# A change to a kernel

A Trainium2 kernel in Tile. Each change is traced through the code before it is run; then its result is given, and at the end why.

## The inputs

From the reference program:

~~~python
kernel_name = 'mk_recurrent_d2_jaxref_r4_5bc175'
~~~

The reference program's inputs, by name, type and shape:

~~~text
L0_attn_x: float32 [4, 1024, 256]
L0_attn_Wz: float32 [256, 256]
L0_attn_bz: float32 [256]
L0_attn_Wh: float32 [256, 256]
L0_attn_bh: float32 [256]
L0_ffn_gate_weight: float32 [16, 256]
L0_ffn_e_bias: float32 [16]
L0_ffn_gate_proj: float32 [16, 128, 256]
L0_ffn_up_proj: float32 [16, 128, 256]
L0_ffn_down_proj: float32 [16, 256, 128]
L1_attn_theta: float32 [16, 16]
L1_attn_W_c: float32 [256, 256]
L1_attn_b_c: float32 [256]
L1_ffn_router_w: float32 [16, 256]
L1_ffn_correction_bias: float32 [16]
L1_ffn_gate_w: float32 [16, 256, 64]
L1_ffn_up_w: float32 [16, 256, 64]
L1_ffn_down_w: float32 [16, 64, 256]
L1_ffn_shared_gate_w: float32 [512, 256]
L1_ffn_shared_up_w: float32 [512, 256]
L1_ffn_shared_down_w: float32 [256, 512]
~~~

## The kernel

This version passes the check below. Lines that stand in the diff are not repeated here, as marked.

~~~python
from contextlib import ExitStack
import concourse.bass as bass
import concourse.tile as tile
from concourse import mybir
# ... lines 5 to 10 stand in the diff
P = 128
B, S, D = 4, 1024, 256
NT = S // P
KC = D // P
# ... lines 15 to 21 stand in the diff
TWO_PI_ANY = (6.28125, 0.00193500518798828125, 3.0199159819567e-07)
INV_2PI = 0.15915494309189535
MAGIC = 12582912.0
HALF_PI = 1.5707963267948966
@with_exitstack
def two_layer_kernel(
    ctx: ExitStack,
    tc: tile.TileContext,
    x: bass.AP,
    wzh: bass.AP,
# ... lines 32 to 40 stand in the diff
    r1w: bass.AP,
    r1b: bass.AP,
    gu1w: bass.AP,
    d1w: bass.AP,
    gus1w: bass.AP,
    ds1w: bass.AP,
    out: bass.AP,
):
    nc = tc.nc
    const = ctx.enter_context(tc.tile_pool(name="const", bufs=1))
    wpool = ctx.enter_context(tc.tile_pool(name="wpool", bufs=1))
    xpool = ctx.enter_context(tc.tile_pool(name="xpool", bufs=1))
    work = ctx.enter_context(tc.tile_pool(name="work", bufs=2))
    small = ctx.enter_context(tc.tile_pool(name="small", bufs=2))
# ... lines 55 to 86 stand in the diff
    nc.sync.dma_start(out=wc_sb, in_=wc)
    bc_sb = const.tile([P, D], F32, tag="bc", name="bc_sb")
    nc.sync.dma_start(out=bc_sb, in_=bc.partition_broadcast(P))
    r1w_sb = const.tile([P, KC, E], F32, tag="r1w", name="r1w_sb")
    nc.sync.dma_start(out=r1w_sb, in_=r1w)
    r1b_sb = const.tile([P, E], F32, tag="r1b", name="r1b_sb")
    nc.sync.dma_start(out=r1b_sb, in_=r1b.partition_broadcast(P))
    ident = const.tile([P, P], F32, tag="ident", name="ident")
    make_identity(nc, ident)
    sel = const.tile([E, E // 2, 2, P // 2], F32, tag="sel", name="sel")
    nc.gpsimd.memset(sel, 0.0)
    nc.gpsimd.affine_select(
        out=sel,
        in_=sel,
        compare_op=ALU.not_equal,
        fill=1.0,
        base=0,
# ... lines 104 to 119 stand in the diff
        at = src
        for part in parts:
            nc.vector.scalar_tensor_tensor(dst, tmp, -part, at, ALU.mult, ALU.add)
            at = dst
        nc.vector.scalar_tensor_tensor(dst, dst, -1.0, dst, ALU.mult, ALU.max)
    cth_tmp = const.tile([P, KC], F32, tag="cth_tmp", name="cth_tmp")
# ... lines 126 to 154 stand in the diff
                for s in range(NS):
                    nc.tensor.transpose(tp[:, s * P : (s + 1) * P], xn[:, s, kc * P : (kc + 1) * P], ident)
                if kc == 0:
                    nc.vector.tensor_copy(xnT[:, kc, q * TB : (q + 1) * TB], tp)
                else:
# ... lines 160 to 176 stand in the diff
            eq.rearrange(flat), place.rearrange(flat), float(quota), eq.rearrange(flat), ALU.is_le, ALU.mult
        )
        nc.vector.tensor_tensor(gt, gt, eq, ALU.add)
        return gt
    def two_of_four(v, tag):
# ... lines 182 to 249 stand in the diff
        sg = work.tile([P, TB], F32, tag="sg", name="sg", bufs=4)
        nc.scalar.activation(sg, g, AF.Silu)
# ... lines 252 to 264 stand in the diff
                            ps,
                            lhsT=wzh_sb[:, kc, c0 : c0 + P],
                            rhs=xnT[:, kc, cols],
                            start=(kc == 0),
# ... lines 269 to 366 stand in the diff
                        lhsT=projT[:, kc, t * P : (t + 1) * P],
                        rhs=projT[:, kc, cols],
                        start=(kc == 0),
                        stop=(kc == KC - 1),
                    )
                es = work.tile([P, TB], F32, tag="act", name="es", bufs=4)
# ... lines 373 to 385 stand in the diff
                es = score(t)
                if last is not None:
# ... lines 388 to 423 stand in the diff
                return gate_up(s1_sb[:, 0, :, u], s1_sb[:, 1, :, u], xr)
            j -= NSH
            u = slice(j * P, (j + 1) * P)
            wide = bank("tp", 2)
# ... lines 428 to 434 stand in the diff
            h = gate_up(gu1_sb[:, 0, :, u], gu1_sb[:, 1, :, u], xr)
            nc.vector.tensor_tensor(h, h, wide, ALU.mult)
            return h
        def down(j, h):
            w = ds1_sb[:, j, :] if j < NSH else d1_sb[:, j - NSH, :]
            for kc in range(KC):
                nc.tensor.matmul(
                    yT[kc], lhsT=w[:, kc * P : (kc + 1) * P], rhs=h, start=(j == 0), stop=(j == NCH - 1)
                )
        last = None
        for j in range(NCH):
            h = hidden(j)
            if last is not None:
                down(*last)
            last = (j, h)
        down(*last)
        gT = []
        for kc in range(KC):
            g = work.tile([P, TB], F32, tag="sg", name="gT", bufs=4)
            nc.scalar.activation(g, yT[kc], AF.Silu)
            gT.append(g)
        for s0 in range(0, NS, 2):
            tp = bank("tp", 2)
            for s in (s0, s0 + 1):
                for kc in range(KC):
# ... lines 460 to 480 stand in the diff
    L0, L1 = "L0_ffn_", "L1_ffn_"
    gate0, up0, down0 = (i[L0 + n] for n in ("gate_proj", "up_proj", "down_proj"))
    by_channel = lambda w: w.transpose(1, 0, 2).reshape(D, -1)
    return {
        "x": i["L0_attn_x"],
        "wzh": _rows(np.concatenate([i["L0_attn_Wz"].T, i["L0_attn_Wh"].T], axis=1)),
# ... lines 487 to 495 stand in the diff
        "r1w": _rows(i[L1 + "router_w"].T),
        "r1b": i[L1 + "correction_bias"],
        "gu1w": np.stack([_rows(by_channel(i[L1 + n])) for n in ("gate_w", "up_w")], axis=1),
        "d1w": _rows(i[L1 + "down_w"].reshape(-1, D)),
        "gus1w": np.stack([_rows(i[L1 + n].T) for n in ("shared_gate_w", "shared_up_w")], axis=1),
        "ds1w": _rows(i[L1 + "shared_down_w"].T),
    }
def kernel(**inputs):
    import numpy as np
    import concourse.bacc as bacc
    from concourse.bass_utils import run_bass_kernel_spmd
    nc = bacc.Bacc("TRN2", target_bir_lowering=False, num_devices=1)
    arrays, args = {}, []
    for name, a in _laid_out({k: np.asarray(v) for k, v in inputs.items()}, np).items():
        a = np.ascontiguousarray(a)
        arrays[f"in_{name}_dram"] = a
        args.append(
            nc.dram_tensor(f"in_{name}_dram", a.shape, mybir.dt.from_np(a.dtype), kind="ExternalInput").ap()
        )
    args.append(nc.dram_tensor("out_dram", (B, S, D), F32, kind="ExternalOutput").ap())
    with tile.TileContext(nc) as tc:
        two_layer_kernel(tc, *args)
    r = run_bass_kernel_spmd(nc, [arrays], core_ids=[0])
    return r.results[0]["out_dram"]
~~~

## The check

Each version is built for the chip and then run in the instruction-level simulator with its race detector on. The run must end, and the outputs must be finite and agree with the reference within bounds. A version can fail by a data race, a semaphore race, a deadlock, NaN or inf, wrong values, a read of memory that it has not written, or a refusal by the build. The simulator fills memory that was never written with NaN and refuses most reads of bytes that still belong to an earlier tile. Tile gives a tile its slot at its first write; tiles of one tag take their slots in the order in which the code first writes them, while other ready work may be reordered; a deadlock over slots is found when the kernel is built.

## Change 1, to the kernel above

~~~diff
--- before.py
+++ after.py
@@ -5,6 +5,8 @@
 from concourse.masks import make_identity
 from concourse._compat import with_exitstack
 F32 = mybir.dt.float32
+F16 = mybir.dt.float16
+I32 = mybir.dt.int32
 AF = mybir.ActivationFunctionType
 ALU = mybir.AluOpType
 AX = mybir.AxisListType
@@ -15,7 +17,14 @@
 TB = 512
 NQ = S // TB
 NS = TB // P
+XB, RB, YB = 5, 3, 3
 E, G = 16, 4
+TOPK = 4
+GROUPS0 = ((0, 1), (2, 3))
+WE = 3 * D
+def slot_tiles(n):
+    most = n * TOPK // P + E - 1
+    return most + most % 2
 EPS = 1e-5
 BIG = 1e30
 TWO_PI_NORMED = (6.28125, 0.0019353071795864769)
@@ -32,9 +41,7 @@
     b_zh: bass.AP,
     r0w: bass.AP,
     r0b: bass.AP,
-    g0w: bass.AP,
-    u0w: bass.AP,
-    d0w: bass.AP,
+    w0: bass.AP,
     theta: bass.AP,
     wc: bass.AP,
     bc: bass.AP,
@@ -55,32 +62,21 @@
     psum = ctx.enter_context(tc.tile_pool(name="psum", bufs=2, space=bass.MemoryType.PSUM))
     def bank(tag, bufs):
         return psum.tile([P, 512], F32, tag=tag, name=tag, bufs=bufs)
-    xt = []
-    def load_x(b):
-        t = xpool.tile([P, NT, D], F32, tag=f"x{b}", name=f"x{b}")
-        xr = x[b].rearrange("(c p) d -> p c d", p=P)
-        for q in range(NQ):
-            nc.sync.dma_start(out=t[:, q * NS : (q + 1) * NS, :], in_=xr[:, q * NS : (q + 1) * NS, :])
-        xt.append(t)
-    load_x(0)
+    def halves(dram, b):
+        return dram[b].rearrange("(c p) d -> p c d", p=P)
+    def load_half(dram, b, q):
+        t = xpool.tile([P, NS, D], F32, tag="x", name="x_half", bufs=XB)
+        nc.sync.dma_start(out=t, in_=halves(dram, b)[:, q * NS : (q + 1) * NS, :])
+        return t
+    x1 = nc.dram_tensor("x1", (B, S, D), F32).ap()
+    r0w_sb = const.tile([P, KC, E], F32, tag="r0w", name="r0w_sb")
+    nc.sync.dma_start(out=r0w_sb, in_=r0w)
+    r0b_sb = const.tile([P, E], F32, tag="r0b", name="r0b_sb")
+    nc.sync.dma_start(out=r0b_sb, in_=r0b.partition_broadcast(P))
     wzh_sb = const.tile([P, KC, 2 * D], F32, tag="wzh", name="wzh_sb")
     nc.sync.dma_start(out=wzh_sb, in_=wzh)
     bzh_sb = const.tile([P, 2 * KC], F32, tag="bzh", name="bzh_sb")
     nc.sync.dma_start(out=bzh_sb, in_=b_zh)
-    r0w_sb = const.tile([P, KC, E], F32, tag="r0w", name="r0w_sb")
-    nc.sync.dma_start(out=r0w_sb, in_=r0w)
-    r0b_sb = const.tile([P, E], F32, tag="r0b", name="r0b_sb")
-    nc.sync.dma_start(out=r0b_sb, in_=r0b.partition_broadcast(P))
-    g0_sb = wpool.tile([P, KC, E * P], F32, tag="wa", name="g0_sb")
-    u0_sb = wpool.tile([P, KC, E * P], F32, tag="wb", name="u0_sb")
-    d0_sb = wpool.tile([P, E, D], F32, tag="wd", name="d0_sb")
-    for i in range(4):
-        cols = slice(i * 4 * P, (i + 1) * 4 * P)
-        nc.sync.dma_start(out=g0_sb[:, :, cols], in_=g0w[:, :, cols])
-        nc.sync.dma_start(out=u0_sb[:, :, cols], in_=u0w[:, :, cols])
-        nc.sync.dma_start(out=d0_sb[:, i * 4 : (i + 1) * 4, :], in_=d0w[:, i * 4 : (i + 1) * 4, :])
-    for b in range(1, B):
-        load_x(b)
     th_sb = const.tile([P, KC], F32, tag="theta", name="th_sb")
     nc.sync.dma_start(out=th_sb, in_=theta)
     wc_sb = const.tile([P, KC, D], F32, tag="wc", name="wc_sb")
@@ -104,16 +100,40 @@
         pattern=[[-2, E // 2], [-1, 2], [0, P // 2]],
         channel_multiplier=1,
     )
+    NG = max(len(g) for g in GROUPS0) * NT
     runs = {}
     for n in (G, E):
-        m = const.tile([P, NT, n], F32, tag=f"run{n}", name=f"run{n}")
+        m = const.tile([P, NG, n], F32, tag=f"run{n}", name=f"run{n}")
         nc.gpsimd.memset(m, 1.0)
         nc.gpsimd.memset(m[:, :, 0:1], 0.0)
         runs[n] = m
+    starts = {}
+    for n in sorted({len(g) * NT for g in GROUPS0}):
+        m = const.tile([P, E, n], F32, tag=f"start{n}", name=f"start{n}")
+        nc.gpsimd.memset(m, 1.0)
+        nc.gpsimd.memset(m[:, :, 0:1], 0.0)
+        starts[n] = m
+    ones = const.tile([P, P], F32, tag="ones", name="ones")
+    nc.gpsimd.memset(ones, 1.0)
+    before_ = const.tile([P, P], F32, tag="before", name="before_")
+    nc.gpsimd.memset(before_, 1.0)
+    nc.gpsimd.affine_select(
+        out=before_, in_=before_, compare_op=ALU.is_gt, fill=0.0, base=0, pattern=[[1, P]], channel_multiplier=-1
+    )
+    count1 = const.tile([P, P], F32, tag="count1", name="count1")
+    nc.gpsimd.iota(count1, [[1, P]], base=1, channel_multiplier=0, allow_small_or_imprecise_dtypes=True)
+    count0 = const.tile([P, slot_tiles(NG * P)], F32, tag="count0", name="count0")
+    nc.gpsimd.iota(
+        count0, [[1, slot_tiles(NG * P)]], base=0, channel_multiplier=0, allow_small_or_imprecise_dtypes=True
+    )
+    token = const.tile([P, NG], F32, tag="token", name="token")
+    nc.gpsimd.iota(token, [[P, NG]], base=-NG * P // 2, channel_multiplier=1, allow_small_or_imprecise_dtypes=True)
     half_pi = const.tile([P, 1], F32, tag="half_pi", name="half_pi")
     nc.gpsimd.memset(half_pi, HALF_PI)
-    nbz_sb = const.tile([P, KC], F32, tag="nbz", name="nbz_sb")
-    nc.vector.tensor_scalar(nbz_sb, bzh_sb[:, 0:KC], -1.0, None, ALU.mult)
+    hb_sb = const.tile([P, 2 * KC], F32, tag="hb", name="hb_sb")
+    nc.vector.tensor_scalar(hb_sb, bzh_sb, 0.5, None, ALU.mult)
+    b2_sb = const.tile([P, 2 * KC], F32, tag="b2", name="b2_sb")
+    nc.vector.tensor_scalar(b2_sb, bzh_sb, 2.0, None, ALU.mult)
     def cos_reduced(dst, src, tmp, parts):
         nc.vector.tensor_scalar(tmp, src, INV_2PI, MAGIC, ALU.mult, ALU.add)
         nc.vector.tensor_scalar(tmp, tmp, MAGIC, None, ALU.subtract)
@@ -126,29 +146,39 @@
     cth = const.tile([P, KC], F32, tag="cth", name="cth")
     cos_reduced(cth, th_sb, cth_tmp, TWO_PI_ANY)
     nc.scalar.activation(cth, cth, AF.Sin, bias=half_pi, scale=-1.0)
-    def norm_transposed(xb):
-        stats = small.tile([P, NT, 6], F32, tag="stats", name="stats")
-        mv = small.tile([P, NT, 2], F32, tag="mv", name="mv")
-        for c in range(NT):
-            nc.vector.bn_stats(stats[:, c, :], xb[:, c, :])
-            nc.vector.bn_aggr(mv[:, c, :], stats[:, c, :])
-        va = small.tile([P, NT], F32, tag="va", name="va")
+    def norms(halves_):
+        n = len(halves_) * NS
+        mv = small.tile([P, n, 2], F32, tag="mv", name="mv", bufs=1)
+        for i, t in enumerate(halves_):
+            stats = small.tile([P, NS, 6], F32, tag="stats", name="stats")
+            for c in range(NS):
+                nc.vector.bn_stats(stats[:, c, :], t[:, c, :])
+                nc.vector.bn_aggr(mv[:, i * NS + c, :], stats[:, c, :])
+        va = small.tile([P, n], F32, tag="va", name="va", bufs=1)
         nc.vector.tensor_scalar(va, mv[:, :, 1], EPS, None, ALU.add)
-        y = small.tile([P, NT], F32, tag="rstd", name="rstd")
+        y = small.tile([P, n], F32, tag="rstd", name="rstd")
         nc.scalar.activation(y, va, AF.Sqrt)
         nc.vector.reciprocal(y, y)
-        t = small.tile([P, NT], F32, tag="newton", name="newton")
+        t = small.tile([P, n], F32, tag="newton", name="newton", bufs=1)
         nc.vector.tensor_tensor(t, y, y, ALU.mult)
         nc.vector.tensor_tensor(t, t, va, ALU.mult)
         nc.vector.tensor_scalar(t, t, -0.5, 1.5, ALU.mult, ALU.add)
         nc.vector.tensor_tensor(y, y, t, ALU.mult)
-        xnT = work.tile([P, KC, S], F32, tag="xnT", name="xnT")
+        shift = small.tile([P, n], F32, tag="shift", name="shift")
+        nc.vector.scalar_tensor_tensor(shift, mv[:, :, 0], -1.0, y, ALU.mult, ALU.mult)
+        return [(shift[:, i * NS : (i + 1) * NS], y[:, i * NS : (i + 1) * NS]) for i in range(len(halves_))]
+    def norm_transposed(halves_, stat, keep=None):
+        xnT = work.tile([P, KC, S], F32, tag="xnT", name="xnT", bufs=2)
         for q in range(NQ):
-            xn = work.tile([P, NS, D], F32, tag="xn", name="xn")
+            xn = work.tile([P, NS, D], F32, tag="r", name="xn", bufs=RB)
+            shift, rstd = stat[q]
             for s in range(NS):
-                c = q * NS + s
-                nc.vector.tensor_scalar(
-                    xn[:, s, :], xb[:, c, :], mv[:, c, 0:1], y[:, c : c + 1], ALU.subtract, ALU.mult
+                nc.scalar.activation(
+                    xn[:, s, :], halves_[q][:, s, :], AF.Identity, bias=shift[:, s : s + 1], scale=rstd[:, s : s + 1]
+                )
+            if keep is not None:
+                nc.sync.dma_start(
+                    out=keep.rearrange("(c p) d -> p c d", p=P)[:, q * NS : (q + 1) * NS, :], in_=xn
                 )
             for kc in range(KC):
                 tp = bank("tp", 2)
@@ -160,17 +190,18 @@
                     nc.scalar.copy(xnT[:, kc, q * TB : (q + 1) * TB], tp)
         return xnT
     def chosen(v, least, quota, n):
-        shape = [P, NT, n]
+        nt = v.shape[1]
+        shape = [P, nt, n]
         flat = "p t n -> p (t n)"
-        gt = small.tile(shape, F32, tag=f"gt{n}", name=f"gt{n}")
+        gt = small.tile(shape, F32, tag=f"gt{n}", name=f"gt{n}", bufs=1)
         nc.vector.tensor_tensor(gt, v, least.to_broadcast(shape), ALU.is_gt)
-        eq = small.tile(shape, F32, tag=f"eq{n}", name=f"eq{n}")
+        eq = small.tile(shape, F32, tag=f"eq{n}", name=f"eq{n}", bufs=1)
         nc.vector.tensor_tensor(eq, v, least.to_broadcast(shape), ALU.is_equal)
-        above = small.tile([P, NT, 1], F32, tag="above", name="above")
+        above = small.tile([P, nt, 1], F32, tag="above", name="above", bufs=1)
         nc.vector.tensor_reduce(above, gt, AX.X, ALU.add)
-        place = small.tile(shape, F32, tag=f"place{n}", name=f"place{n}")
+        place = small.tile(shape, F32, tag=f"place{n}", name=f"place{n}", bufs=1)
         nc.vector.tensor_tensor_scan(
-            place.rearrange(flat), runs[n].rearrange(flat), eq.rearrange(flat), 0.0, ALU.mult, ALU.add
+            place.rearrange(flat), runs[n][:, 0:nt, :].rearrange(flat), eq.rearrange(flat), 0.0, ALU.mult, ALU.add
         )
         nc.vector.tensor_tensor(place, place, above.to_broadcast(shape), ALU.add)
         nc.vector.scalar_tensor_tensor(
@@ -182,68 +213,170 @@
         m = v.shape[1] // 4
         tt = nc.vector.tensor_tensor
         pair = v.rearrange("p (n two) -> p n two", two=2)
-        hi = small.tile([P, 2 * m], F32, tag=f"hi{tag}", name=f"hi{tag}")
-        lo = small.tile([P, 2 * m], F32, tag=f"lo{tag}", name=f"lo{tag}")
+        hi = small.tile([P, 2 * m], F32, tag=f"hi{tag}", name=f"hi{tag}", bufs=1)
+        lo = small.tile([P, 2 * m], F32, tag=f"lo{tag}", name=f"lo{tag}", bufs=1)
         tt(hi, pair[:, :, 0], pair[:, :, 1], ALU.max)
         tt(lo, pair[:, :, 0], pair[:, :, 1], ALU.min)
         hi2 = hi.rearrange("p (n two) -> p n two", two=2)
         lo2 = lo.rearrange("p (n two) -> p n two", two=2)
-        first = small.tile([P, m], F32, tag=f"first{tag}", name=f"first{tag}")
-        second = small.tile([P, m], F32, tag=f"second{tag}", name=f"second{tag}")
-        rest = small.tile([P, m], F32, tag=f"rest{tag}", name=f"rest{tag}")
+        first = small.tile([P, m], F32, tag=f"first{tag}", name=f"first{tag}", bufs=1)
+        second = small.tile([P, m], F32, tag=f"second{tag}", name=f"second{tag}", bufs=1)
+        rest = small.tile([P, m], F32, tag=f"rest{tag}", name=f"rest{tag}", bufs=1)
         tt(first, hi2[:, :, 0], hi2[:, :, 1], ALU.max)
         tt(second, hi2[:, :, 0], hi2[:, :, 1], ALU.min)
         tt(rest, lo2[:, :, 0], lo2[:, :, 1], ALU.max)
         tt(second, second, rest, ALU.max)
         return first, second
-    def route(xnT, rw, rb, masked_low):
-        shape = [P, NT, E]
+    def route(xnTs, rw, rb, masked_low):
+        nt = len(xnTs) * NT
+        shape = [P, nt, E]
         flat = "p t e -> p (t e)"
         lg = bank("tp", 2)
-        for c in range(NT):
-            for kc in range(KC):
-                nc.tensor.matmul(
-                    lg[:, c * E : (c + 1) * E],
-                    lhsT=xnT[:, kc, c * P : (c + 1) * P],
-                    rhs=rw[:, kc, :],
-                    start=(kc == 0),
-                    stop=(kc == KC - 1),
-                )
+        for i, xnT in enumerate(xnTs):
+            for c in range(NT):
+                at = (i * NT + c) * E
+                for kc in range(KC):
+                    nc.tensor.matmul(
+                        lg[:, at : at + E],
+                        lhsT=xnT[:, kc, c * P : (c + 1) * P],
+                        rhs=rw[:, kc, :],
+                        start=(kc == 0),
+                        stop=(kc == KC - 1),
+                    )
         sc = small.tile(shape, F32, tag="sc", name="sc")
-        nc.scalar.activation(sc.rearrange(flat), lg[:, 0 : NT * E], AF.Sigmoid)
-        sb = small.tile(shape, F32, tag="sb", name="sb")
+        nc.scalar.activation(sc.rearrange(flat), lg[:, 0 : nt * E], AF.Sigmoid)
+        sb = small.tile(shape, F32, tag="sb", name="sb", bufs=1)
         nc.vector.tensor_tensor(sb, sc, rb.unsqueeze(1).to_broadcast(shape), ALU.add)
         first, second = two_of_four(sb.rearrange(flat), "e")
-        gs = small.tile([P, NT, G], F32, tag="gs", name="gs")
+        gs = small.tile([P, nt, G], F32, tag="gs", name="gs", bufs=1)
         gflat = "p t g -> p (t g)"
         nc.vector.tensor_tensor(gs.rearrange(gflat), first, second, ALU.add)
         _, least = two_of_four(gs.rearrange(gflat), "g")
         gm = chosen(gs, least.unsqueeze(2), 2, G)
-        four = [P, NT, G, E // G]
+        four = [P, nt, G, E // G]
         grouped = "p t (g k) -> p t g k"
         nc.vector.tensor_tensor(
             sb.rearrange(grouped, g=G), sb.rearrange(grouped, g=G), gm.unsqueeze(3).to_broadcast(four), ALU.mult
         )
         if masked_low:
-            pen = small.tile([P, NT, G], F32, tag="pen", name="pen")
+            pen = small.tile([P, nt, G], F32, tag="pen", name="pen", bufs=1)
             nc.vector.tensor_scalar(pen, gm, BIG, -BIG, ALU.mult, ALU.add)
             nc.vector.tensor_tensor(
                 sb.rearrange(grouped, g=G), sb.rearrange(grouped, g=G), pen.unsqueeze(3).to_broadcast(four), ALU.add
             )
-        top = small.tile([P, NT, 8], F32, tag="top", name="top")
-        for c in range(NT):
+        top = small.tile([P, nt, 8], F32, tag="top", name="top", bufs=1)
+        for c in range(nt):
             nc.vector.max(top[:, c, :], sb[:, c, :])
         em = chosen(sb, top[:, :, 3:4], 4, E)
-        comb = small.tile(shape, F32, tag="comb", name="comb", bufs=3)
-        nc.vector.tensor_tensor(comb, sc, em, ALU.mult)
-        den = small.tile([P, NT, 1], F32, tag="cden", name="cden")
+        nc.vector.tensor_tensor(sc, sc, em, ALU.mult)
+        return em, sc
+    def normalized(comb):
+        nt = comb.shape[1]
+        den = small.tile([P, nt, 1], F32, tag="cden", name="cden", bufs=1)
         nc.vector.tensor_reduce(den, comb, AX.X, ALU.add)
         nc.vector.tensor_scalar(den, den, 1e-20, None, ALU.add)
         nc.vector.reciprocal(den, den)
-        nc.vector.tensor_tensor(comb, comb, den.to_broadcast(shape), ALU.mult)
+        nc.vector.tensor_tensor(comb, comb, den.to_broadcast([P, nt, E]), ALU.mult)
         return comb
+    def places(em, g):
+        nt = em.shape[1]
+        ns = slot_tiles(nt * P)
+        shape = [P, nt, E]
+        flat = "p t e -> p (t e)"
+        inside = bank("tp", 2)
+        nc.tensor.matmul(inside[:, 0 : nt * E], lhsT=before_, rhs=em.rearrange(flat), start=True, stop=True)
+        total = bank("tp", 2)
+        nc.tensor.matmul(total[:, 0 : nt * E], lhsT=ones, rhs=em.rearrange(flat), start=True, stop=True)
+        in_tile = total[:, 0 : nt * E].rearrange("p (t e) -> p t e", e=E)
+        tot = small.tile([P, E, nt], F32, tag=f"eq{E}", name="tot", bufs=1)
+        nc.vector.tensor_copy(tot.rearrange("p e t -> p t e"), in_tile)
+        upto = small.tile([P, E, nt], F32, tag=f"place{E}", name="upto", bufs=1)
+        nc.vector.tensor_tensor_scan(
+            upto.rearrange("p e t -> p (e t)"),
+            starts[nt].rearrange("p e t -> p (e t)"),
+            tot.rearrange("p e t -> p (e t)"),
+            0.0,
+            ALU.mult,
+            ALU.add,
+        )
+        tiles = small.tile([P, E], F32, tag="tiles", name="tiles", bufs=1)
+        nc.vector.tensor_scalar(tiles, upto[:, :, nt - 1], 1.0 / P, 0.5 - 0.5 / P, ALU.mult, ALU.add)
+        nc.vector.tensor_scalar(tiles, tiles, MAGIC, None, ALU.add)
+        nc.vector.tensor_scalar(tiles, tiles, MAGIC, None, ALU.subtract)
+        last = small.tile([P, E], F32, tag=f"last{g}", name="last", bufs=1)
+        nc.vector.tensor_tensor_scan(last, ones[:, 0:E], tiles, 0.0, ALU.mult, ALU.add)
+        base = small.tile([P, E, 1], F32, tag="base", name="base", bufs=1)
+        nc.vector.tensor_tensor(base[:, :, 0], last, tiles, ALU.subtract)
+        nc.vector.tensor_scalar(base, base, float(P), 1.0, ALU.mult, ALU.add)
+        nc.vector.tensor_tensor(upto, upto, tot, ALU.subtract)
+        nc.vector.tensor_tensor(upto, upto, base.to_broadcast([P, E, nt]), ALU.add)
+        pos = small.tile(shape, F32, tag=f"pos{g}", name="pos", bufs=1)
+        nc.vector.tensor_tensor(
+            pos, inside[:, 0 : nt * E].rearrange("p (t e) -> p t e", e=E), upto.rearrange("p e t -> p t e"), ALU.add
+        )
+        nc.vector.tensor_tensor(pos, pos, em, ALU.mult)
+        top = small.tile([P, nt, 8], F32, tag=f"slot{g}", name="slot", bufs=1)
+        for c in range(nt):
+            nc.vector.max(top[:, c, :], pos[:, c, :])
+        ptile = small.tile([P, nt, TOPK], F32, tag="ptile", name="ptile", bufs=1)
+        nc.vector.tensor_scalar(ptile, top[:, :, 0:TOPK], 1.0 / P, -0.5 - 0.5 / P, ALU.mult, ALU.add)
+        nc.vector.tensor_scalar(ptile, ptile, MAGIC, None, ALU.add)
+        nc.vector.tensor_scalar(ptile, ptile, MAGIC, None, ALU.subtract)
+        pin = small.tile([P, nt, TOPK], F32, tag="pin", name="pin", bufs=1)
+        nc.vector.scalar_tensor_tensor(pin, ptile, -float(P), top[:, :, 0:TOPK], ALU.mult, ALU.add)
+        lst = bank("tp", 2)
+        for c in range(nt):
+            for k in range(TOPK):
+                at = small.tile([P, P], F16, tag="at", name="at", bufs=4)
+                nc.gpsimd.tensor_scalar(at, count1, pin[:, c, k : k + 1], None, ALU.is_equal)
+                who = small.tile([P, ns], F16, tag="who", name="who", bufs=4)
+                nc.vector.tensor_scalar(
+                    who, count0[:, 0:ns], ptile[:, c, k : k + 1], token[:, c : c + 1], ALU.is_equal, ALU.mult
+                )
+                nc.tensor.matmul(
+                    lst[:, 0:ns],
+                    lhsT=at,
+                    rhs=who,
+                    start=(c == 0 and k == 0),
+                    stop=(c == nt - 1 and k == TOPK - 1),
+                )
+        who_in = small.tile([P, ns], I32, tag=f"who_in{g}", name="who_in", bufs=1)
+        nc.vector.tensor_scalar(who_in, lst[:, 0:ns], float(NG * P // 2), None, ALU.add)
+        nc.vector.tensor_scalar(who_in, who_in, float(nt * P - 1), None, ALU.min)
+        slot = small.tile([P, nt, TOPK], I32, tag=f"slot_i{g}", name="slot_i", bufs=1)
+        nc.vector.tensor_scalar(slot, top[:, :, 0:TOPK], -1.0, None, ALU.add)
+        of_tile = small.tile([1, ns], I32, tag=f"of_tile{g}", name="of_tile", bufs=1)
+        expert = small.tile([1, ns, 1], F32, tag="expert", name="expert", bufs=1)
+        for t in range(0, ns, 32):
+            n = min(32, ns - t)
+            done = small.tile([1, n, E], F32, tag="hit", name="done", bufs=1)
+            nc.vector.tensor_tensor(
+                done,
+                last[0:1, :].unsqueeze(1).to_broadcast([1, n, E]),
+                count0[0:1, t : t + n].unsqueeze(2).to_broadcast([1, n, E]),
+                ALU.is_le,
+            )
+            nc.vector.tensor_reduce(expert[:, t : t + n, :], done, AX.X, ALU.add)
+        nc.vector.tensor_scalar(of_tile, expert[:, :, 0], float(E - 1), float(WE), ALU.min, ALU.mult)
+        return who_in, slot, top, pos, of_tile
+    def weights_by_slot(comb, top, pos, g):
+        nt = comb.shape[1]
+        w = small.tile([P, nt, TOPK], F32, tag=f"wk{g}", name="wk", bufs=1)
+        for i in range(0, nt, NT):
+            ts = slice(i, i + NT)
+            shape = [P, NT, TOPK, E]
+            hit = small.tile(shape, F32, tag="hit", name="hit", bufs=1)
+            nc.vector.tensor_tensor(
+                hit,
+                pos[:, ts, :].unsqueeze(2).to_broadcast(shape),
+                top[:, ts, 0:TOPK].unsqueeze(3).to_broadcast(shape),
+                ALU.is_equal,
+            )
+            nc.vector.tensor_tensor(hit, hit, comb[:, ts, :].unsqueeze(2).to_broadcast(shape), ALU.mult)
+            nc.vector.tensor_reduce(w[:, ts, :].unsqueeze(3), hit, AX.X, ALU.add)
+        return w
     def gate_up(wg, wu, xr):
-        g, u = bank("mm", 4), bank("mm", 4)
+        g, u = bank("mm", 2), bank("gu", 2)
         for ps, w in ((g, wg), (u, wu)):
             for kc in range(KC):
                 nc.tensor.matmul(ps, lhsT=w[:, kc, :], rhs=xr[:, kc, :], start=(kc == 0), stop=(kc == KC - 1))
@@ -252,13 +385,16 @@
         h = work.tile([P, TB], F32, tag="act", name="act", bufs=4)
         nc.vector.tensor_tensor(h, sg, u, ALU.mult)
         return h
-    def prep0(b):
-        xnT = norm_transposed(xt[b])
-        hT = work.tile([P, KC, S], F32, tag="big_a", name="hT", bufs=3)
+    rows_in = [nc.dram_tensor(f"rows_in{g}", (len(s) * S, D), F32).ap() for g, s in enumerate(GROUPS0)]
+    rows_out = [
+        nc.dram_tensor(f"rows_out{g}", (slot_tiles(len(s) * S) * P, D), F32).ap() for g, s in enumerate(GROUPS0)
+    ]
+    def gru(xnT):
+        hT = work.tile([P, KC, S], F32, tag="big_a", name="hT", bufs=2)
         for q in range(NQ):
             cols = slice(q * TB, (q + 1) * TB)
             for c in range(KC):
-                pk, pp = bank("mm", 4), bank("mm", 4)
+                pk, pp = bank("mm", 2), bank("mm", 2)
                 for ps, c0 in ((pk, c * P), (pp, D + c * P)):
                     for kc in range(KC):
                         nc.tensor.matmul(
@@ -269,98 +405,209 @@
                             stop=(kc == KC - 1),
                         )
                 w = work.tile([P, 4, TB], F32, tag="big_b", name="gru")
-                z, co, sp, rl = (w[:, i, :] for i in range(4))
-                bh = bzh_sb[:, KC + c : KC + c + 1]
-                nc.scalar.activation(z, pk, AF.Sigmoid, bias=bzh_sb[:, c : c + 1])
-                nc.scalar.activation(co, pk, AF.Sigmoid, bias=nbz_sb[:, c : c + 1], scale=-1.0)
-                nc.scalar.activation(sp, pp, AF.Sigmoid, bias=bh)
-                nc.vector.tensor_scalar(rl, pp, bh, 0.0, ALU.add, ALU.max)
-                nc.vector.scalar_tensor_tensor(sp, sp, 0.5, rl, ALU.min, ALU.add)
-                nc.vector.tensor_tensor(z, z, sp, ALU.mult)
-                before = 0.5 if q == 0 else hT[:, c, q * TB - 1 : q * TB]
-                nc.vector.tensor_tensor_scan(hT[:, c, cols], co, z, before, ALU.mult, ALU.add)
-        comb = route(xnT, r0w_sb, r0b_sb, False)
-        return xnT, hT, comb
-    def ffn0(b, q, xnT, hT, comb):
-        xr = xnT[:, :, q * TB : (q + 1) * TB]
-        y = work.tile([P, NS, D], F32, tag="y", name="y", bufs=3)
-        def down(e, h):
+                tz, co, tg, rl = (w[:, i, :] for i in range(4))
+                nc.scalar.activation(tz, pk, AF.Tanh, bias=hb_sb[:, c : c + 1], scale=0.5)
+                nc.scalar.activation(tg, pp, AF.Tanh, bias=hb_sb[:, KC + c : KC + c + 1], scale=0.5)
+                nc.scalar.activation(rl, pp, AF.Relu, bias=b2_sb[:, KC + c : KC + c + 1], scale=2.0)
+                nc.vector.tensor_scalar(co, tz, -0.5, 0.5, ALU.mult, ALU.add)
+                nc.vector.tensor_scalar(tz, tz, 0.5, 0.5, ALU.mult, ALU.add)
+                nc.vector.scalar_tensor_tensor(tg, tg, 0.0, rl, ALU.min, ALU.add)
+                nc.vector.scalar_tensor_tensor(tg, tg, 1.0, tz, ALU.add, ALU.mult)
+                before = 1.0 if q == 0 else hT[:, c, q * TB - 1 : q * TB]
+                nc.vector.tensor_tensor_scan(hT[:, c, cols], co, tg, before, ALU.mult, ALU.add)
+        return hT
+    def experts0(g, who_in, of_tile):
+        ns = who_in.shape[1]
+        offsets = {}
+        def fetch(j):
+            xs = work.tile([P, 2, D], F32, tag="sg", name="xs", bufs=4)
+            for i in range(2):
+                nc.gpsimd.indirect_dma_start(
+                    out=xs[:, i, :],
+                    out_offset=None,
+                    in_=rows_in[g],
+                    in_offset=bass.IndirectOffsetOnAxis(ap=who_in[:, 2 * j + i : 2 * j + i + 1], axis=0),
+                )
+            return xs
+        def turn(xs):
+            tp = bank("tp", 2)
+            for i in range(2):
+                for kc in range(KC):
+                    at = (i * KC + kc) * P
+                    nc.tensor.transpose(tp[:, at : at + P], xs[:, i, kc * P : (kc + 1) * P], ident)
+            xT = work.tile([P, 2, KC, P], F32, tag="xT", name="xT")
+            nc.scalar.copy(xT.rearrange("p i k t -> p (i k t)"), tp)
+            return xT
+        def offset(t):
+            if t not in offsets:
+                n = min(8, ns - t)
+                _, values = nc.values_load_multi_w_load_instructions(
+                    of_tile[0:1, t : t + n],
+                    engines=[mybir.EngineType.PE],
+                    min_val=0,
+                    max_val=(E - 1) * WE,
+                    skip_runtime_bounds_check_because="the kernel holds it to the last expert's",
+                )
+                for i, v in enumerate(values):
+                    offsets[t + i] = v
+            return offsets[t]
+        def hidden(j, xT):
+            ps = bank("gu", 2)
+            for i in range(2):
+                off = offset(2 * j + i)
+                for kc in range(KC):
+                    nc.tensor.matmul(
+                        ps[:, i * D : (i + 1) * D],
+                        lhsT=xT[:, i, kc, :],
+                        rhs=w0_sb[:, bass.ds(off + kc * D, D)],
+                        start=(kc == 0),
+                        stop=(kc == KC - 1),
+                    )
+            gu = ps.rearrange("p (i w h) -> p i w h", i=2, w=2)
+            sg = work.tile([P, 2, P], F32, tag="sg0", name="sg0")
+            nc.scalar.activation(sg, gu[:, :, 0, :], AF.Silu)
+            h = work.tile([P, 2, P], F32, tag="h0", name="h0")
+            nc.vector.tensor_tensor(h, sg, gu[:, :, 1, :], ALU.mult)
+            return h
+        def turn_hidden(h):
+            tp = bank("tp", 2)
+            for i in range(2):
+                nc.tensor.transpose(tp[:, i * P : (i + 1) * P], h[:, i, :], ident)
+            hT = work.tile([P, 2, P], F32, tag="hT0", name="hT0")
+            nc.vector.tensor_copy(hT.rearrange("p i t -> p (i t)"), tp[:, 0 : 2 * P])
+            return hT
+        def down(j, hT):
+            ps = bank("acc", 2)
+            for i in range(2):
+                nc.tensor.matmul(
+                    ps[:, i * D : (i + 1) * D],
+                    lhsT=hT[:, i, :],
+                    rhs=w0_sb[:, bass.ds(offset(2 * j + i) + 2 * D, D)],
+                    start=True,
+                    stop=True,
+                )
+            o = work.tile([P, 2, D], F32, tag="act", name="o", bufs=4)
+            flat = o.rearrange("p i d -> p (i d)")
+            if j % 2:
+                nc.vector.tensor_copy(flat, ps)
+            else:
+                nc.scalar.copy(flat, ps)
+            at = rows_out[g].rearrange("(n p) d -> p n d", p=P)
+            nc.sync.dma_start(out=at[:, 2 * j : 2 * j + 2, :], in_=o)
+        n = ns // 2
+        xs, xT, h, hT = {}, {}, {}, {}
+        for j in range(-2, n + 1):
+            if j + 2 < n:
+                xs[j + 2] = fetch(j + 2)
+                xT[j + 2] = turn(xs.pop(j + 2))
+            if 0 <= j + 1 < n:
+                h[j + 1] = hidden(j + 1, xT.pop(j + 1))
+            if 0 <= j < n:
+                hT[j] = turn_hidden(h.pop(j))
+            if 0 <= j - 1:
+                down(j - 1, hT.pop(j - 1))
+    def gated0(g, i, b, hT, slot, w):
+        for q in range(NQ):
+            xs = load_half(x, b, q)
+            y = work.tile([P, NS, D], F32, tag="y", name="y", bufs=YB)
             for s in range(NS):
-                if s % 2 == 0:
-                    ps = bank("acc", 2)
-                o = ps[:, (s % 2) * D : (s % 2 + 1) * D]
-                nc.tensor.matmul(o, lhsT=h[:, s * P : (s + 1) * P], rhs=d0_sb[:, e, :], start=True, stop=True)
-                w = comb[:, q * NS + s, e : e + 1]
-                if e == 0:
-                    nc.vector.tensor_scalar(y[:, s, :], o, w, None, ALU.mult)
-                else:
-                    nc.vector.scalar_tensor_tensor(y[:, s, :], o, w, y[:, s, :], ALU.mult, ALU.add)
-        last = None
-        for e in range(E):
-            cols = slice(e * P, (e + 1) * P)
-            h = gate_up(g0_sb[:, :, cols], u0_sb[:, :, cols], xr)
-            if last is not None:
-                down(*last)
-            last = (e, h)
-        down(*last)
-        nc.scalar.activation(y, y, AF.Silu)
-        for s0 in range(0, NS, 2):
-            tp = bank("tp", 2)
-            for s in (s0, s0 + 1):
-                c = q * NS + s
-                for kc in range(KC):
-                    at = (s - s0) * D + kc * P
-                    nc.tensor.transpose(tp[:, at : at + P], hT[:, kc, c * P : (c + 1) * P], ident)
-            yg = y[:, s0 : s0 + 2, :]
-            xs = xt[b][:, q * NS + s0 : q * NS + s0 + 2, :]
-            nc.vector.tensor_tensor(yg, yg, tp.rearrange("p (s d) -> p s d", d=D), ALU.mult)
-            nc.vector.tensor_tensor(xs, xs, yg, ALU.add)
-    now = prep0(0)
-    for b in range(B):
-        ahead = prep0(b + 1) if b + 1 < B else None
-        for q in range(NQ):
-            ffn0(b, q, *now)
-        now = ahead
-    gu1_sb = wpool.tile([P, 2, KC, E * 64], F32, tag="wa", name="gu1_sb")
+                c = i * NT + q * NS + s
+                r = work.tile([P, TOPK, D], F32, tag="r", name="r", bufs=RB)
+                for k in range(TOPK):
+                    nc.gpsimd.indirect_dma_start(
+                        out=r[:, k, :],
+                        out_offset=None,
+                        in_=rows_out[g],
+                        in_offset=bass.IndirectOffsetOnAxis(ap=slot[:, c, k : k + 1], axis=0),
+                    )
+                nc.vector.tensor_scalar(y[:, s, :], r[:, 0, :], w[:, c, 0:1], None, ALU.mult)
+                for k in range(1, TOPK):
+                    nc.vector.scalar_tensor_tensor(
+                        y[:, s, :], r[:, k, :], w[:, c, k : k + 1], y[:, s, :], ALU.mult, ALU.add
+                    )
+            nc.scalar.activation(y, y, AF.Silu)
+            for s0 in range(0, NS, 2):
+                tp = bank("tp", 2)
+                for s in (s0, s0 + 1):
+                    c = q * NS + s
+                    for kc in range(KC):
+                        at = (s - s0) * D + kc * P
+                        nc.tensor.transpose(tp[:, at : at + P], hT[:, kc, c * P : (c + 1) * P], ident)
+                yg = y[:, s0 : s0 + 2, :]
+                nc.vector.scalar_tensor_tensor(
+                    yg, yg, 0.5, tp.rearrange("p (s d) -> p s d", d=D), ALU.mult, ALU.mult
+                )
+                nc.vector.tensor_tensor(xs[:, s0 : s0 + 2, :], xs[:, s0 : s0 + 2, :], yg, ALU.add)
+            nc.sync.dma_start(out=halves(x1, b)[:, q * NS : (q + 1) * NS, :], in_=xs)
+    def prep0(g):
+        hs = {b: [load_half(x, b, q) for q in range(NQ)] for b in GROUPS0[g]}
+        stat = norms([t for b in GROUPS0[g] for t in hs[b]])
+        xnTs = [
+            norm_transposed(hs[b], stat[i * NQ : (i + 1) * NQ], rows_in[g][i * S : (i + 1) * S, :])
+            for i, b in enumerate(GROUPS0[g])
+        ]
+        em, comb = route(xnTs, r0w_sb, r0b_sb, False)
+        who_in, slot, top, pos, of_tile = places(em, g)
+        w = weights_by_slot(normalized(comb), top, pos, g)
+        return xnTs, who_in, slot, w, of_tile
+    xnTs, *routed0 = prep0(0)
+    w0_sb = wpool.tile([P, E * WE], F32, tag="w", name="w0_sb")
+    for i in range(4):
+        cols = slice(i * 4 * WE, (i + 1) * 4 * WE)
+        nc.sync.dma_start(out=w0_sb[:, cols], in_=w0[:, cols])
+    hTs = [gru(t) for t in xnTs]
+    experts0(0, routed0[0], routed0[3])
+    xnTs, *routed1 = prep0(1)
+    for i, b in enumerate(GROUPS0[0]):
+        gated0(0, i, b, hTs[i], routed0[1], routed0[2])
+    experts0(1, routed1[0], routed1[3])
+    hTs = [gru(t) for t in xnTs]
+    for i, b in enumerate(GROUPS0[1]):
+        gated0(1, i, b, hTs[i], routed1[1], routed1[2])
+    w1_sb = wpool.tile([P, 9216], F32, tag="w", name="w1_sb")
+    gu1_sb = w1_sb[:, 0:4096].rearrange("p (w k n) -> p w k n", w=2, k=KC)
     nc.sync.dma_start(out=gu1_sb, in_=gu1w)
-    d1_sb = wpool.tile([P, E // 2, D], F32, tag="wd", name="d1_sb")
+    d1_sb = w1_sb[:, 4096:6144].rearrange("p (j d) -> p j d", d=D)
     nc.sync.dma_start(out=d1_sb, in_=d1w)
-    s1_sb = wpool.tile([P, 3, KC, 512], F32, tag="wb", name="s1_sb")
+    s1_sb = w1_sb[:, 6144:9216].rearrange("p (w k n) -> p w k n", w=3, k=KC)
     nc.sync.dma_start(out=s1_sb[:, 0:2], in_=gus1w)
     ds1_sb = s1_sb[:, 2].rearrange("p k (a d) -> p (k a) d", d=D)
     nc.sync.dma_start(out=ds1_sb, in_=ds1w)
     def prep1(b):
-        xnT = norm_transposed(xt[b])
-        k = work.tile([P, KC, S], F32, tag="big_b", name="k")
-        projT = work.tile([P, KC, S], F32, tag="big_a", name="projT", bufs=3)
-        cos_reduced(projT, xnT, k, TWO_PI_NORMED)
-        nc.scalar.activation(projT, projT, AF.Sin, bias=half_pi, scale=-1.0)
-        for kc in range(KC):
-            nc.vector.tensor_scalar(projT[:, kc, :], projT[:, kc, :], cth[:, kc : kc + 1], None, ALU.mult)
-        proj = work.tile([P, NT, D], F32, tag="big_b", name="proj")
+        hs = [load_half(x1, b, q) for q in range(NQ)]
+        xnT = norm_transposed(hs, norms(hs))
+        projT = work.tile([P, KC, S], F32, tag="big_a", name="projT", bufs=2)
+        for q in range(NQ):
+            cols = slice(q * TB, (q + 1) * TB)
+            k = work.tile([P, KC, TB], F32, tag="r", name="k", bufs=RB)
+            pq = projT[:, :, cols]
+            cos_reduced(pq, xnT[:, :, cols], k, TWO_PI_NORMED)
+            nc.scalar.activation(pq, pq, AF.Sin, bias=half_pi, scale=-1.0)
+            for kc in range(KC):
+                nc.vector.tensor_scalar(projT[:, kc, cols], projT[:, kc, cols], cth[:, kc : kc + 1], None, ALU.mult)
+        val = work.tile([P, NT, D], F32, tag="big_b", name="val")
         for c in range(0, NT, 2):
-            tp = bank("tp", 2)
+            ps = bank("tp", 2)
             for i in range(2):
                 for kc in range(KC):
-                    at = i * D + kc * P
-                    nc.tensor.transpose(tp[:, at : at + P], projT[:, kc, (c + i) * P : (c + i + 1) * P], ident)
-            nc.scalar.copy(proj[:, c : c + 2, :].rearrange("p c d -> p (c d)"), tp)
-        comb = route(xnT, r1w_sb, r1b_sb, True)
-        combT = small.tile([E, S], F32, tag="combT", name="combT")
-        for q in range(NQ):
-            tp = bank("tp", 2)
-            for s in range(NS):
-                nc.tensor.transpose(tp[0:E, s * P : (s + 1) * P], comb[:, q * NS + s, :], ident)
-            nc.vector.tensor_copy(combT[:, q * TB : (q + 1) * TB], tp[0:E, :])
-        return xnT, projT, proj, combT
-    def attend(projT, proj):
-        oT = work.tile([P, KC, S], F32, tag="big_a", name="oT", bufs=3)
+                    nc.tensor.matmul(
+                        ps[:, i * D : (i + 1) * D],
+                        lhsT=projT[:, kc, (c + i) * P : (c + i + 1) * P],
+                        rhs=wc_sb[:, kc, :],
+                        start=(kc == 0),
+                        stop=(kc == KC - 1),
+                    )
+            nc.scalar.copy(val[:, c : c + 2, :].rearrange("p c d -> p (c d)"), ps)
+        comb = normalized(route([xnT], r1w_sb, r1b_sb, True)[1])
+        return xnT, projT, val, comb
+    def attend(projT, val):
         den = small.tile([P, NT, NQ], F32, tag="den", name="den")
+        blocks = []
         for q in range(NQ):
             cols = slice(q * TB, (q + 1) * TB)
-            av = [bank("acc", 2) for _ in range(KC)]
+            av = [bank("acc", 2) for _ in range(NS // 2)]
             def score(t):
-                ps = bank("mm", 4)
+                ps = bank("mm", 2)
                 for kc in range(KC):
                     nc.tensor.matmul(
                         ps,
@@ -373,13 +620,14 @@
                 nc.scalar.activation(es, ps, AF.Exp, scale=0.25, accum_out=den[:, t, q : q + 1])
                 return es
             def gather(t, es):
-                for kc in range(KC):
+                for s in range(NS):
                     nc.tensor.matmul(
-                        av[kc],
-                        lhsT=proj[:, t, kc * P : (kc + 1) * P],
-                        rhs=es,
-                        start=(t == 0),
+                        av[s // 2][:, (s % 2) * D : (s % 2 + 1) * D],
+                        lhsT=es[:, s * P : (s + 1) * P],
+                        rhs=val[:, t, :],
+                        start=(t == 0 and s % 2 == 0),
                         stop=(t == NT - 1),
+                        skip_group_check=True,
                     )
             last = None
             for t in range(NT):
@@ -388,36 +636,35 @@
                     gather(*last)
                 last = (t, es)
             gather(*last)
-            nc.vector.tensor_copy(oT[:, 0, cols], av[0])
-            nc.scalar.copy(oT[:, 1, cols], av[1])
+            sv = work.tile([P, NS, D], F32, tag="y", name="sv", bufs=YB)
+            for s in range(0, NS, 2):
+                to = sv[:, s : s + 2, :].rearrange("p s d -> p (s d)")
+                if s == 0:
+                    nc.vector.tensor_copy(to, av[s // 2])
+                else:
+                    nc.scalar.copy(to, av[s // 2])
+            blocks.append(sv)
         rden = small.tile([P, NT], F32, tag="rden", name="rden")
         nc.vector.tensor_tensor(rden, den[:, :, 0], den[:, :, 1], ALU.add)
         nc.vector.reciprocal(rden, rden)
-        blocks = []
         for q in range(NQ):
-            sv = work.tile([P, NS, D], F32, tag="y", name="sv", bufs=3)
             for s in range(NS):
+                sv = blocks[q][:, s, :]
                 c = q * NS + s
-                if s % 2 == 0:
-                    ps = bank("tp", 2)
-                o = ps[:, (s % 2) * D : (s % 2 + 1) * D]
-                for kc in range(KC):
-                    nc.tensor.matmul(
-                        o,
-                        lhsT=oT[:, kc, c * P : (c + 1) * P],
-                        rhs=wc_sb[:, kc, :],
-                        start=(kc == 0),
-                        stop=(kc == KC - 1),
-                    )
-                nc.vector.scalar_tensor_tensor(sv[:, s, :], o, rden[:, c : c + 1], bc_sb, ALU.mult, ALU.add)
-            blocks.append(sv)
+                nc.vector.scalar_tensor_tensor(sv, sv, rden[:, c : c + 1], bc_sb, ALU.mult, ALU.add)
         return blocks
     NSH = 512 // P
     NCH = NSH + E // 2
-    def ffn1(b, q, xnT, combT, sv):
+    def ffn1(b, q, xnT, comb, sv):
         cols = slice(q * TB, (q + 1) * TB)
         xr = xnT[:, :, cols]
+        xs = load_half(x1, b, q)
         yT = [bank("acc", 2) for _ in range(KC)]
+        combT = small.tile([E, TB], F32, tag="combT", name="combT")
+        tp = bank("tp", 2)
+        for s in range(NS):
+            nc.tensor.transpose(tp[0:E, s * P : (s + 1) * P], comb[:, q * NS + s, :], ident)
+        nc.vector.tensor_copy(combT, tp[0:E, :])
         def hidden(j):
             if j < NSH:
                 u = slice(j * P, (j + 1) * P)
@@ -428,7 +675,7 @@
             nc.tensor.matmul(
                 wide,
                 lhsT=sel[:, j].rearrange("k h i -> k (h i)"),
-                rhs=combT[:, cols],
+                rhs=combT,
                 start=True,
                 stop=True,
             )
@@ -460,21 +707,17 @@
                     at = (s - s0) * D + kc * P
                     nc.tensor.transpose(tp[:, at : at + P], gT[kc][:, s * P : (s + 1) * P], ident)
             ss = sv[:, s0 : s0 + 2, :]
-            xs = xt[b][:, q * NS + s0 : q * NS + s0 + 2, :]
             nc.vector.tensor_tensor(ss, ss, tp.rearrange("p (s d) -> p s d", d=D), ALU.mult)
-            nc.vector.tensor_tensor(xs, xs, ss, ALU.add)
-        nc.sync.dma_start(
-            out=out[b].rearrange("(c p) d -> p c d", p=P)[:, q * NS : (q + 1) * NS, :],
-            in_=xt[b][:, q * NS : (q + 1) * NS, :],
-        )
+            nc.vector.tensor_tensor(xs[:, s0 : s0 + 2, :], xs[:, s0 : s0 + 2, :], ss, ALU.add)
+        nc.sync.dma_start(out=halves(out, b)[:, q * NS : (q + 1) * NS, :], in_=xs)
     now = prep1(0)
     for b in range(B):
-        xnT, projT, proj, combT = now
-        blocks = attend(projT, proj)
-        ahead = prep1(b + 1) if b + 1 < B else None
+        xnT, projT, val, comb = now
+        blocks = attend(projT, val)
         for q in range(NQ):
-            ffn1(b, q, xnT, combT, blocks[q])
-        now = ahead
+            ffn1(b, q, xnT, comb, blocks[q])
+            if q == 0 and b + 1 < B:
+                now = prep1(b + 1)
 def _rows(a):
     return a.reshape(-1, P, *a.shape[1:]).swapaxes(0, 1)
 def _laid_out(i, np):
@@ -487,9 +730,17 @@
         "b_zh": np.concatenate([i["L0_attn_bz"].reshape(KC, P), i["L0_attn_bh"].reshape(KC, P)]).T,
         "r0w": _rows(i[L0 + "gate_weight"].T),
         "r0b": i[L0 + "e_bias"],
-        "g0w": _rows(gate0.transpose(2, 0, 1).reshape(D, -1)),
-        "u0w": _rows(up0.transpose(2, 0, 1).reshape(D, -1)),
-        "d0w": down0.transpose(2, 0, 1),
+        "w0": np.concatenate(
+            [
+                w
+                for e in range(E)
+                for w in (
+                    *(np.concatenate([gate0[e].T[k], up0[e].T[k]], axis=1) for k in (slice(0, P), slice(P, D))),
+                    down0[e].T,
+                )
+            ],
+            axis=1,
+        ),
         "theta": i["L1_attn_theta"].reshape(KC, P).T,
         "wc": _rows(i["L1_attn_W_c"].T),
         "bc": i["L1_attn_b_c"],
~~~

### Trace

1. Hunks in order.
 - Constants: F16, I32, XB/RB/YB = 5/3/3, TOPK, GROUPS0, WE = 768, `slot_tiles`.
 - Arguments: `w0` replaces three weights.
 - Loads: `load_half` (tag "x", 5 slots), DRAM `x1`, layer-0 weight loads moved.
 - Constants in SBUF: `runs`, `starts`, `ones`, `before_`, `count1`, `count0`, `token`, `hb_sb`, `b2_sb`.
 - Norm: split into `norms` and `norm_transposed`, with `keep` written to DRAM.
 - Routing: `chosen`, `two_of_four`, `route` sized by nt; new `normalized`, `places`, `weights_by_slot`.
 - `gate_up`: banks mm 2 and gu 2.
 - Layer 0: `gru` on a doubled state, `experts0` with indirect gathers and register offsets, `gated0`.
 - Layer 1: one "w" tile, `val` instead of `proj`, swapped attention product, `combT` per half.
 - Host layout: `w0`.

2. PSUM: tags tp, mm, gu, acc at two banks each make exactly 8. In `places`, `inside` and `total` take both tp slots. `lst` needs one of these two slots; their last readers, the copy into `tot` and the `pos` add, are both written earlier. No cycle.

3. SBUF bytes per partition, small tiles rounded to 32.
 - const 16608 (wzh 4096, sel 4096, wc 2048, the rest small).
 - wpool 12288·4 = 49152; xpool 5·4096 = 20480.
 - work: xnT, big_a, big_b 16384 each; r, y 12288 each; sg, act 8192 each; xT 4096; sg0, h0, hT0 2048 each; 100352 in all.
 - small: combT 4096, sc 2048, hit 2048, pos 2048, gt16/eq16/place16/sb 1024 each, slot 1024, at 1024, the others together about 10000; 25344 in all.
 - Sum 211936 against about 208 KiB (about 212,800 bytes), the figure the Trainium skill's SBUF page gives as usable. It fits by about 900 bytes.

4. Is the slot arithmetic right? `before_` keeps 1 where i − p > 0, so the product counts earlier partitions. `upto` scans with `starts[16]` resetting at each expert. `tiles` rounds count/128 + 0.5 − 0.5/128: 0 gives 0, 1 gives 1, 128 gives 1, 129 gives 2. `base` is 128·(earlier tiles) + 1, so `pos` is one-based. For `ptile`, 1 and 128 give 0 and 129 gives 1; `pin` then lies in 1..128, matching `count1`, whose base is 1. Hence `slot` = top − 1 is the right row.

5. Can F16 lose a token number? `token` is −1024 + 128c + p, so −1024..1023, exact in F16. Each slot receives at most one non-zero product and `lst` is fp32. An empty slot gives 0 + 1024, a valid row; the last trip c=15, k=3 has `stop`. GpSimd's `at` touches SBUF only.

6. Bounds: 2048·4/128 = 64, plus 15 is 79, made even as 80. `done` runs in pieces of 32, 32 and 16, at most 512 floats in tag "hit". Unused tiles count 16 and are held to 15, so an offset is at most 11520; with 2·256 + 256 it ends at 12288, the tile's width. Row numbers are held to 2047 of 2048.

7. `experts0` trips, n = 40. j=−2: fetch and turn 0. j=−1: turn 1, hidden 0. j=0: turn 2, hidden 1, turn_hidden 0. A middle trip, j=20, ends with down 19. j=40: down 39. All 80 tiles of `rows_out` are written. `xT`, `h0` and `hT0` hold at most two live tiles each, equal to their slots. `offset` loads eight registers at 0, 8, …, 72; `down(j-1)` reads ones already cached.

8. Host columns per expert are gate k0 | up k0 | gate k1 | up k1 | down. `off + kc*D` covers gate and up for kc, and `off + 2*D` the down block. The rearrangement "p (i w h)" separates gate from up.

9. DRAM round trips: are `rows_in`, `rows_out` and `x1` read after the write lands? Two DMAs on one queue are unordered by the Trainium skill's DMA page, so a completion wait is needed. The gathers name the whole tensor (`in_=rows_in[g]`, `in_=rows_out[g]`), and the `x1` halves use the same slices on both sides, with all writes issued before the reads in code order. Tile generates waits from traced accesses; nothing printed hides these accesses from it. Residual risk stays here.

10. GRU: does doubling hold? tanh of the halved argument gives 2σ − 1. min(tg, 0) + 2·relu + 1 = 2·(min(σ, 0.5) + relu). Initial state 1.0 = 2·0.5; `gated0` multiplies by 0.5. The biases `hb_sb` and `b2_sb` agree with scales 0.5 and 2.0.

11. Norm: `shift` = −mean·rstd, and Identity gives x·rstd + shift. `stat[q]` has one pair per half, sliced four per half.

12. Attention `gather`: two column groups of 256 share a bank. t=0, s=0 has `start`, which clears the bank's bits. s=1 has none and overwrites, since its columns' bits are clear. t=1..7 accumulate, with no second start. The Trainium skill's PSUM page allows exactly this for disjoint columns. `es` is stored key by query and `val[:, t, :]` is by key, so the product is query by channel. Scores are symmetric, so `den` by key still serves as the query's denominator. Applying `wc` to `projT` first is the same linear map.

13. Lifetimes. "x": `prep0` holds four of five. xnT: group 0 is read by `gru` before `prep0(1)` writes. big_a: `gated0(0, …)` reads the hTs before the second `gru`. `em` (gt16, one slot) is read through `places` before the next route. `tot` and `upto` reuse eq16 and place16 after `chosen` ended with them. In layer 1, xnT and sc keep batches b and b+1 in two slots; "y" has three for two blocks, and the next two come after `ffn1(b, 0)` frees one. `w1_sb` waits for the last reader of `w0_sb`.

14. w1 views: 4096 = 2·2·1024, 2048 = 8·256, 3072 = 3·2·512; all sources match. New operands: `pos` and the `yg` multiply each read one tensor from PSUM; every PSUM engine write is a matmul or transpose.

15. Weighing: no step led to a failure. The riskiest accesses are the gathers from `rows_out`, closed by `in_=rows_out[g]` naming the whole written tensor, and the tight SBUF total, closed by the 211936-byte sum. The expectation is a pass, with ordering through DRAM and space as the remaining doubt.

Verdict before the run: it passes the check (chance of passing: 82 in 100).

### Result

The version passed the check. It also gave the right result on a Trainium2 chip.

## Why change 1 passed

A near version deadlocked:

~~~text
DeadlockException: Deadlock detected!
Tile x_half_7500 (needed by I-7501, InstDMACopy from kernel.py::69) is waiting for a slot of tag 'x' of pool 'xpool' (bufs=5); all of that tag's slots are held by x_half_6189, x_half_6546, x_half_6950, x_half_7307, x_half_7498.
Tile combT_6176 (needed by I-6182, InstTensorCopy from kernel.py::607) is waiting for a slot of tag 'combT' (without tag= or offset=, a tile's tag is its name) of pool 'small' (bufs=1); all of that tag's slots are held by combT_5606.
[cut]
~~~

From that version to this one:

~~~diff
--- before.py
+++ after.py
@@ -600,11 +600,5 @@
             nc.scalar.copy(val[:, c : c + 2, :].rearrange("p c d -> p (c d)"), ps)
         comb = normalized(route([xnT], r1w_sb, r1b_sb, True)[1])
-        combT = small.tile([E, S], F32, tag="combT", name="combT", bufs=1)
-        for q in range(NQ):
-            tp = bank("tp", 2)
-            for s in range(NS):
-                nc.tensor.transpose(tp[0:E, s * P : (s + 1) * P], comb[:, q * NS + s, :], ident)
-            nc.vector.tensor_copy(combT[:, q * TB : (q + 1) * TB], tp[0:E, :])
-        return xnT, projT, val, combT
+        return xnT, projT, val, comb
     def attend(projT, val):
         den = small.tile([P, NT, NQ], F32, tag="den", name="den")
@@ -662,9 +656,14 @@
     NSH = 512 // P
     NCH = NSH + E // 2
-    def ffn1(b, q, xnT, combT, sv):
+    def ffn1(b, q, xnT, comb, sv):
         cols = slice(q * TB, (q + 1) * TB)
         xr = xnT[:, :, cols]
         xs = load_half(x1, b, q)
         yT = [bank("acc", 2) for _ in range(KC)]
+        combT = small.tile([E, TB], F32, tag="combT", name="combT")
+        tp = bank("tp", 2)
+        for s in range(NS):
+            nc.tensor.transpose(tp[0:E, s * P : (s + 1) * P], comb[:, q * NS + s, :], ident)
+        nc.vector.tensor_copy(combT, tp[0:E, :])
         def hidden(j):
             if j < NSH:
@@ -677,5 +676,5 @@
                 wide,
                 lhsT=sel[:, j].rearrange("k h i -> k (h i)"),
-                rhs=combT[:, cols],
+                rhs=combT,
                 start=True,
                 stop=True,
@@ -714,8 +713,8 @@
     now = prep1(0)
     for b in range(B):
-        xnT, projT, val, combT = now
+        xnT, projT, val, comb = now
         blocks = attend(projT, val)
         for q in range(NQ):
-            ffn1(b, q, xnT, combT, blocks[q])
+            ffn1(b, q, xnT, comb, blocks[q])
             if q == 0 and b + 1 < B:
                 now = prep1(b + 1)
~~~

The easiest break is the software pipeline at the end: `prep1(b + 1)` is written between `ffn1(b, 0)` and `ffn1(b, 1)`, so anything carried from batch b must outlive it.

In the near version `prep1` itself made the full-width `combT` with `bufs=1`. The copy for the next batch needs the only slot, while `ffn1(b, 1)`, written later, still reads the old one through `rhs=combT[:, cols]`. The message names the pair: combT_6176, needed by the InstTensorCopy, waits and combT_5606 holds the slot.

The message is cut and does not print why that later reader could not go first. Likely the "tp" tag closes the circle: the two `tp` banks holding the transposes of the next batch are freed only by the blocked copies, and `wide = bank("tp", 2)` in `ffn1(b, 1)` is first written after them. The full "x" tag is then likely a consequence: later loads hold its five slots.

Here `prep1` returns `comb`, which sits in tag "sc" of pool `small` with two slots, one for b and one for b+1. `combT` is a half-width tile made, copied and read inside one `ffn1`, with two slots, so no copy waits for a reader written after it. The deciding rule, first writes in code order per tag, is among the stated check rules; the holding pair is from the message.

The trace in hindsight. The deciding step is 13: "xnT and sc keep batches b and b+1 in two slots" covers what now crosses `prep1(b + 1)`. It omits `combT` and the "tp" order inside `ffn1`, where the near version probably locked, so the real risk is only partly closed.

Step 3 is false in one figure only: the other small tiles are "about 10000". Recounted, with `pen` at 128 bytes because only layer 1 makes it, they come to 8960. The tiles it names come to 16384, so the pool is 25344 as stated, and the sum of 211936 and the room of about 900 bytes hold.

The run settles the space doubt and, in the simulator, the DRAM ordering of step 9; the chip run gave the right result separately.

To carry over. When a pipelined stage is written between two consumers of the previous batch, check every tile it hands over for a second slot, and check that no copy it needs waits on a reader written later that needs the same PSUM tag.
